# A change to a kernel

A Trainium2 kernel in raw Bass. Each change is traced through the code before it is run; then its result is given, and at the end why.

## The inputs

From the reference program:

~~~python
kernel_name = 'mk_seq_preln_d2_jaxref_r4_515e0a'
~~~

The reference program's inputs, by name, type and shape:

~~~text
L0_attn_x: float32 [4, 1024, 256]
L0_attn_W_in: float32 [256, 1024]
L0_attn_W_A: float32 [512, 16]
L0_attn_W_B: float32 [512, 16]
L0_attn_W_C: float32 [512, 16]
L0_attn_W_out: float32 [512, 256]
L0_attn_norm_w: float32 [512]
L0_ffn_gate_w: float32 [8, 256]
L0_ffn_gate_b: float32 [8]
L0_ffn_w1: float32 [8, 256, 512]
L0_ffn_b1: float32 [8, 512]
L0_ffn_w2: float32 [8, 512, 256]
L0_ffn_b2: float32 [8, 256]
L1_attn_W_qkv: float32 [768, 256]
L1_attn_W_o: float32 [256, 256]
L1_ffn_Wr: float32 [256, 16]
L1_ffn_Wg: float32 [16, 256, 128]
L1_ffn_Wu: float32 [16, 256, 128]
L1_ffn_Wd: float32 [16, 128, 256]
L1_ffn_Sg: float32 [256, 256]
L1_ffn_Su: float32 [256, 256]
L1_ffn_Sd: float32 [256, 256]
~~~

## The kernel

This version passes the check below. Parts that the changes do not touch are left out, as marked.

~~~python
import concourse.bass as bass
from concourse import mybir
from contextlib import ExitStack
FP32 = mybir.dt.float32
FP32R = mybir.dt.float32r
BF16 = mybir.dt.bfloat16
U32 = mybir.dt.uint32
ALU = mybir.AluOpType
ACT = mybir.ActivationFunctionType
AXX = mybir.AxisListType.X
P = 128
H = P // 2
BATCH, SEQ, DM = 4, 1024, 256
TOK = BATCH * SEQ
NT = TOK // P
TPB = SEQ // P
KD = DM // P
LN_EPS = 1e-5
DI, NS = 512, 16
KI = DI // P
NH, HD = 16, 16
RMS_EPS = 1.1920929e-07
class Chain:
    def __init__(self, eng, sem, per_tile):
        self.eng, self.sem, self.per, self.k, self.base = eng, sem, per_tile, 0, 0
    def at(self, t):
        assert self.k in (0, self.per), (self.k, self.per)
        self.base, self.k = t * self.per, 0
    def step(self, ins):
        ins.then_inc(self.sem, 1)
        self.k += 1
        return ins
    def wait(self):
        self.eng.wait_ge(self.sem, self.base + self.k)
    def link(self, ins):
        self.step(ins)
        self.wait()
# ... lines 38 to 42 left out
def wait(eng, sem, value):
    if not isinstance(value, int) or value > 0:
        eng.wait_ge(sem, value)
# ... lines 46 to 49 left out
def interleaved(eng, tiles, steps, unroll=2):
    lags = max(lag for lag, _ in steps)
    first = -(-(lags + 2) // unroll) * unroll
    def at(tau):
        for lag, step in steps:
            if 0 <= tau - lag < tiles:
                step(tau - lag, (tau - lag) // unroll, (tau - lag) % unroll)
# ... lines 57 to 67 left out
    c["ident"] = ident = sb("ident", [P, P])
# ... lines 69 to 109 left out
CAP = TOK + P
G = 2
NG = NT // G
def front(nc, sb, pb, sem, c, x_in, w_in_dram, w_abc_dram, w_out_dram, norm_w_dram, x1_dram, w_gate_dram, gate_b_dram,
          gathered, kept, E, fetch):
    ident, mhalf, one, neg_one, causal4 = c["ident"], c["mhalf"], c["one"], c["neg_one"], c["causal4"]
# ... lines 116 to 119 left out
    n_list = 2 * NT + E - 1
    prob_all, tile_list = kept["prob"], kept["tiles"]
    best_all, pos_f_all, moved = kept["best_at"], kept["pos_f"], kept["moved"]
# ... lines 123 to 128 left out
    x_t = sb("x_t", [P, 3, B4, DM])
# ... lines 130 to 132 left out
    rstd = sb("rstd", [P, B4])
    xn = sb("xn", [P, B4, DM])
    xnt = sb("xnt", [P, 2, KD, P])
# ... lines 136 to 169 left out
    total = sb("total", [P, B4])
    inv = sb("inv", [P, B4])
    best = sb("best", [P, B4, 8])
    best_at = sb("best_at", [P, B4, 8], U32)
# ... lines 174 to 179 left out
    pos_f = sb("pos_f", [P, B4, 2])
    pos = sb("pos", [P, 2, B4, 2], U32)
    experts = kept["experts"]
    zeros = sb("zeros", [P, DM])
    earlier = sb("earlier", [P, P], BF16)
    all_ones = sb("all_ones", [P, P], BF16)
    region = sb("region", [P, E])
    count = sb("count", [P, E])
    count_i = sb("count_i", [P, E], U32)
    n_tiles = sb("n_tiles", [P, E])
    one_e = sb("one_e", [P, E])
    end = sb("end", [P, E])
# ... lines 192 to 198 left out
    ps_y = pb("ps_y", [P, KI, P])
# ... lines 200 to 209 left out
    w_in_loaded, w_abc_loaded, w_out_loaded, w_gate_loaded, w_steps, zeroed, set_up = (sem("p_" + n) for n in (
        "w_in_loaded", "w_abc_loaded", "w_out_loaded", "w_gate_loaded", "w_steps", "zeroed", "set_up"))
    x_loaded = [sem(f"p_x_loaded{s}") for s in range(3)]
# ... lines 213 to 229 left out
    scattered = c["moved"]["r0_scattered"]
# ... lines 231 to 238 left out
    def live(ch):
        return 0 <= ch < C
    with nc.Block() as block:
        @block.sync
        def _(sp):
            def load(ch):
                wait(sp, x1_ready, B4 * (ch - 2))
                sp.dma_start(x_t[:, ch % 3], chunk(x_in, ch)).then_inc(x_loaded[ch % 3], 16)
            def store(ch):
                sp.wait_ge(x1_ready, B4 * (ch + 1))
                sp.dma_start(chunk(x1_dram, ch), x1[:, ch % 2]).then_inc(x1_stored[ch % 2], 16)
# ... lines 250 to 283 left out
            def gate(k, b):
                n = B4 * k + b
                pool.wait_ge(gated_ready, n + 1)
                pool.wait_ge(sig_ready, 2 * n + 2)
                nc.gpsimd.tensor_tensor(xi[:, k % 2, b, :], xi[:, k % 2, b, :], sig_z[:, n % 2, :],
                                        ALU.mult).then_inc(xi_ready, 1)
# ... lines 290 to 369 left out
            def gate(k, b):
                n = B4 * k + b
                dve.wait_ge(sig_ready, 2 * n + 1)
                wait(dve, st_done, k - 1)
                nc.vector.tensor_tensor(xi[:, k % 2, b, :], ps_h[0][:], sig_a[:, n % 2, :], ALU.mult).then_inc(gated_ready, 1)
# ... lines 375 to 704 left out
        def _(pe):
# ... lines 706 to 932 left out
            pe.wait_ge(entry_ready, 2)
            for i in range(2):
# ... lines 935 to 941 stand in the diff
    blocks, w_down, b_down = down
# ... lines 943 to 953 stand in the diff
    ps_x = pb(name + "ps_x", [P, KD, P])
    ps_h = [pb(f"{name}ps_h{s}", [P, width]) for s in range(2)]
    ps_ht = [pb(f"{name}ps_ht{s}", [P, blocks, P]) for s in range(2)]
    ps_y = [pb(f"{name}ps_y{s}", [P, DM]) for s in range(2)]
    x_loaded = [sem(f"{name}x_loaded{s}") for s in range(RING)]
    stored = [sem(f"{name}stored{s}") for s in range(RING)]
    xt_done, xt_ready, h_done, sig_ready, gated, h_ready, ht_done, ht_ready, y_done, y_ready = (sem(name + n) for n in (
# ... lines 961 to 966 left out
    def live(t):
        return 0 <= t < n_list
    with nc.Block() as block:
        @block.sync
        def _(sp):
            row = {}
            def load(t):
# ... lines 974 to 982 stand in the diff
            def look_up(t):
                expert.update(enumerate(entries(pe, t, 0, E - 1), t))
            def turn_x(t):
                pe.wait_ge(x_loaded[t % RING], 16 * (t // RING) + 16)
# ... lines 987 to 990 left out
            def go_up(t):
                pe.wait_ge(xt_ready, t + 1)
                wait(pe, h_ready, t - 1)
                for j in range(KD):
                    last = nc.tensor.matmul(ps_h[t % 2][:], xt[:, t % 2, j, :], w_up[:, j, bass.ts(expert[t], width)],
                                            start=(j == 0), stop=(j == KD - 1))
                last.then_inc(h_done, 1)
# ... lines 998 to 1003 left out
            def go_down(t):
                pe.wait_ge(ht_ready, t + 1)
                wait(pe, y_ready, t - 1)
                for j in range(blocks):
                    last = nc.tensor.matmul(ps_y[t % 2][:], ht[:, t % 2, j, :], w_down[:, j, bass.ts(expert[t], DM)],
                                            start=(j == 0), stop=(j == blocks - 1))
                last.then_inc(y_done, 1)
# ... lines 1011 to 1024 left out
        def _(dve):
            expert = {}
            def hide(t):
# ... lines 1028 to 1031 left out
                if relu:
                    nc.vector.tensor_tensor(h[:, t % 2, :], ps_h[t % 2][:], b_up[:, bass.ts(expert[t], width)], ALU.add).then_inc(h_ready, 1)
                else:
                    dve.wait_ge(sig_ready, t + 1)
                    nc.vector.tensor_tensor(act_g[:, t % 2, :], ps_h[t % 2][:, 0:hidden], sig[:, t % 2, :], ALU.mult).then_inc(gated, 1)
                    dve.wait_ge(gated, t + 1)
                    nc.vector.tensor_tensor(h[:, t % 2, :], ps_h[t % 2][:, hidden:2 * hidden], act_g[:, t % 2, :], ALU.mult).then_inc(h_ready, 1)
            def finish(t):
                dve.wait_ge(y_done, t + 1)
                wait(dve, stored[t % RING], 16 * (t // RING))
                if b_down is not None:
# ... lines 1043 to 1051 stand in the diff
                    finish(i - 3)
        @block.scalar
        def _(act):
            def copy_x(t):
                act.wait_ge(xt_done, t + 1)
                wait(act, h_done, t - 1)
                nc.scalar.activation(xt[:, t % 2], ps_x[:], ACT.Copy).then_inc(xt_ready, 1)
            def sigmoid(t):
                act.wait_ge(h_done, t + 1)
                wait(act, gated, t - 1)
                nc.scalar.activation(sig[:, t % 2, :], ps_h[t % 2][:, 0:hidden], ACT.Sigmoid).then_inc(sig_ready, 1)
            def copy_h(t):
                act.wait_ge(ht_done, t + 1)
                wait(act, y_done, t - 1)
                nc.scalar.activation(ht[:, t % 2], ps_ht[t % 2][:], ACT.Relu if relu else ACT.Copy).then_inc(ht_ready, 1)
            def store(t):
                act.wait_ge(y_ready, t + 1)
                act.dma_start(outputs[t * P:(t + 1) * P, :], y[:, t % RING, :]).then_inc(stored[t % RING], 16)
            for i in range(n_list + 4):
                if live(i):
                    copy_x(i)
                if not relu and live(i - 1):
# ... lines 1074 to 1083 stand in the diff
    TG = J * P
    groups = NT // J
    QK = 2 * DM
# ... lines 1087 to 1092 left out
    turn = sb("d_turn", [P, 2, SEQ])
    x_t = sb("d_x", [P, 2, J, DM])
    ye = sb("d_ye", [P, 2, J, 2, DM])
# ... lines 1096 to 1100 left out
    rstd = sb("d_rstd", [P, J])
    bias = sb("d_bias", [P, J])
    xn = sb("d_xn", [P, J, DM])
    xnt = sb("d_xnt", [P, KD, TG])
# ... lines 1105 to 1109 left out
    ps_xnt = pb("d_ps_xnt", [P, KD, TG])
# ... lines 1111 to 1119 left out
    x_loaded = [sem(f"d_x_loaded{s}") for s in range(2)]
    gathered = c["moved"]["d_gathered"]
# ... lines 1122 to 1126 left out
    def turned(g, n, part):
        first = part * QK + n // 2 * DM
        return qkt_dram[first:first + DM, bass.ts(g, TG)].rearrange("(h e i) t -> e h i t", e=2, i=HI)[n % 2]
    def live(g):
        return 0 <= g < groups
    with nc.Block() as block:
        @block.sync
        def _(sp):
            def load(g):
                wait(sp, x2_ready, J * (g - 1))
                sp.dma_start(x_t[:, g % 2], rows(x_dram, g)).then_inc(x_loaded[g % 2], 16)
# ... lines 1138 to 1165 left out
        def _(pool):
# ... lines 1167 to 1352 left out
QW = 2 * P
# ... lines 1354 to 1362 left out
def attention(nc, sb, pb, sem, c, q_first, k_first, first_loaded, qkt_dram, v_dram, heads_dram, inv_dram, fetch):
    ident = c["ident"]
    pairs = BATCH * PAIRS
    NC = TPB
    VR = HD + 1
    KS = 4 * HD
    STC = 4 * P
    area = sum((NC - kc) * P for kc in range(NC))
    NST = area // STC
# ... lines 1372 to 1387 left out
    HALF = NC // 2
# ... lines 1389 to 1397 left out
    region = {(kc, h): (max(kc, HALF * h) * P, (HALF * (h + 1) - max(kc, HALF * h)) * P)
              for kc in range(NC) for h in range(kc // HALF, 2)}
    order = [[(0, 0)], [(0, 1)], [(1, 1)], [(2, 1)], [(3, 1)], [(4, 1)], [(1, 0), (3, 0)], [(2, 0), (6, 1)], [(5, 1), (7, 1)]]
    chunks, place, diagonals = [], {}, []
# ... lines 1402 to 1431 left out
    filled, set_up = sem("t_filled"), sem("t_set_up")
    qk_loaded = [first_loaded] + [sem(f"t_qk_loaded{s}") for s in range(1, RINGQ)]
    row_loaded = [sem(f"t_row_loaded{s}") for s in range(RINGQ)]
    stored = [sem(f"t_stored{s}") for s in range(2)]
# ... lines 1436 to 1438 left out
    ring = []
# ... lines 1440 to 1450 left out
    def live(p):
        return 0 <= p < pairs
    with nc.Block() as block:
        @block.sync
        def _(sp):
            def load(p):
                wait(sp, st_done, NX * (p - RINGQ) + NX)
                load_heads(sp, p, qs[p % RINGQ], ks[p % RINGQ], qkt_dram, qk_loaded[p % RINGQ])
# ... lines 1459 to 1468 left out
            def store(p):
                sp.wait_ge(att_ready, p + 1)
                sp.dma_start(heads_dram[p], att[:, p % 2, :]).then_inc(stored[p % 2], 16)
# ... lines 1472 to 1535 left out
        def _(dve):
            nc.vector.memset(row_max[:], 0.0).then_inc(filled, 1)
            nc.vector.memset(ks[0][KS:P].bitcast(FP32), 1.0).then_inc(filled, 1)
            nc.vector.memset(ps_o[:], 0.0).then_inc(filled, 1)
            dve.wait_ge(set_up, 1)
            for p in range(pairs):
                wait(dve, maxt_done, p - 1)
                for x, (head, qc, k0, keys) in enumerate(row_pieces[p % 2]):
                    dve.wait_ge(s_done, NP * p + x + 1)
                    at = head * NC + qc
                    final = k0 + keys == (qc + 1) * P
                    if k0:
                        dve.wait_ge(piece_ready, NP * p + x - 1)
                    floor = first_max[:, p % 2, at:at + 1] if k0 else -3.0e38
                    to = (row_max if final else first_max)[:, p % 2, at:at + 1]
                    masks = later[:, STC + P - keys:] if final else later[:, 0:keys]
                    nc.vector.tensor_tensor_reduce(out=seen[:, (NP * p + x) % (RS + 1), 0:keys], in0=bank_of(p, x)[:, 0:keys], in1=masks, scale=1.0,
                                                   scalar=floor, op0=ALU.add, op1=ALU.max, accum_out=to).then_inc(piece_ready, 1)
            dve.wait_ge(sums_loaded, 16 * (BATCH - 1))
            nc.vector.reciprocal(sums, sums).then_inc(inv_ready, 1)
        @block.scalar
        def _(act):
# ... lines 1558 to 1562 left out
            def exponentials(p, i):
# ... lines 1564 to 1566 left out
                base = (i % NST) * STC
                nc.scalar.activation(probs[:, p % 2, i // NST, base:base + STC], ps_st[(NX * p + i) % RT][:], ACT.Exp,
                                     scale=HD ** -0.5).then_inc(exp_ready, 1)
# ... lines 1570 to 1586 left out
        def _(pe):
# ... lines 1588 to 1618 left out
            def average(p, r):
# ... lines 1620 to 1622 left out
                steps = [lane[r] for lane in lanes]
# ... lines 1624 to 1627 left out
                for g, (head, kc, q0, width, col) in enumerate(steps):
                    _, at, first = place[kc, q0 // STC]
# ... lines 1630 to 1640 left out
            for step in range(LAST):
# ... lines 1642 to 1651 left out
                        piece(p, x)
                if j in avg_at and live(q - 1):
# ... lines 1654 to 1659 stand in the diff
    return inv_dram[b * PAIRS:(b + 1) * PAIRS].rearrange("p w (c q) -> (p w c) q", q=P)
def back(nc, sb, pb, sem, c, E, heads_dram, inv_dram, res_dram, gathered, w_o_dram, w_gate_dram, total, xnt,
# ... lines 1662 to 1668 stand in the diff
    w_gate = sb("k_w_gate", [P, KD, E])
    sums = sb("k_sums", [P, P])
    inv = sb("k_inv", [P, P])
# ... lines 1672 to 1674 left out
    res = sb("k_res", [P, R, G, DM])
    stats = sb("k_stats", [P, G, 6])
    mean_var = sb("k_mean_var", [P, 2, G, 2])
# ... lines 1678 to 1684 stand in the diff
    both = sb("k_both", [P, G + 1, E], BF16)
    free_row = sb("k_free_row", [P, E])
    row = sb("k_row", [P, G, E])
# ... lines 1688 to 1694 stand in the diff
    count = sb("k_count", [P, E])
    count_i = sb("k_count_i", [P, E], U32)
    n_tiles = sb("k_n_tiles", [P, E])
    one_e = sb("k_one_e", [P, E])
    end = sb("k_end", [P, E])
# ... lines 1700 to 1706 left out
    ps_xnt = [pb(f"k_ps_xnt{s}", [P, KD, G * P]) for s in range(2)]
# ... lines 1708 to 1712 left out
    (w_o_loaded, w_loaded, sums_loaded, inv_ready, inv_stored, set_up, scaled_ready, wo_done, x_ready, ln_steps, var_ready,
     rstd_ready, bias_ready, xn_ready, xt_done, xt_ready, logits_done,
     logits_taken, best_ready, top_steps, both_ready, rank_done, row_ready, place_steps, pos_ready, shifted_ready,
     exp_ready, list_steps, entry_ready, list_done, list_ready, padded) = (sem("n_" + n) for n in (
        "w_o_loaded", "w_loaded", "sums_loaded", "inv_ready", "inv_stored", "set_up", "scaled_ready", "wo_done", "x_ready",
        "ln_steps", "var_ready", "rstd_ready", "bias_ready", "xn_ready", "xt_done", "xt_ready", "logits_done", "logits_taken", "best_ready", "top_steps", "both_ready", "rank_done",
        "row_ready", "place_steps", "pos_ready", "shifted_ready", "exp_ready", "list_steps", "entry_ready", "list_done",
# ... lines 1720 to 1725 stand in the diff
        @block.sync
        def _(sp):
            def load(g):
                s, batch, w = g % R, g // 4, g % 4
                if g == NG - 4:
                    sp.wait_ge(inv_stored, 16)
                wait(sp, x_ready, g - R + 1)
                pairs = slice(batch * PAIRS, (batch + 1) * PAIRS)
                for kd, part in ((0, 3 - w), (1, w)):
                    cols = slice(kd * QW, (kd + 1) * QW)
                    sp.dma_start(headst[:, s, kd, :], heads_dram[pairs, part * 32:part * 32 + HD, cols]).then_inc(x_loaded[s], 16)
                    sp.dma_start(inv_t[:, s, kd, :], inv_dram[pairs, part:part + 1, cols]
                                 .broadcast_to([PAIRS, HD, QW])).then_inc(x_loaded[s], 16)
                sp.dma_start(res[:, s], res_dram[g * G * P:(g + 1) * G * P, :].rearrange("(j p) n -> p j n", p=P)).then_inc(x_loaded[s], 16)
# ... lines 1740 to 1743 left out
            for g in range(3, NG):
                if g == 7:
# ... lines 1746 to 1752 stand in the diff
            for e0 in range(0, E, 4):
                rows = nc.values_load_multi_w_load_instructions(
                    pad_row[0:1, e0:e0 + 4], engines=[sp.engine], min_val=0, max_val=(E - 1) * CAP + TOK,
                    skip_runtime_bounds_check_because="a row is a region's start and a count of at most all tokens")[1]
                for at in rows:
                    sp.dma_start(gathered[bass.ds(at, P), :], zeros[:]).then_inc(padded, 16)
            sp.wait_ge(padded, 32 * E)
        @block.gpsimd
        def _(pool):
            for tile, value in ((zeros, 0.0), (one_e, 1.0), (earlier, 1.0), (all_ones, 1.0), (both, 0.0)):
                nc.gpsimd.memset(tile[:], value).then_inc(set_up, 1)
            for tile, step, n in ((experts, 1, E), (free_row, CAP, E), (region, CAP, E)):
                nc.gpsimd.iota(tile[:], pattern=[[step, n]], base=0, channel_multiplier=0,
# ... lines 1766 to 1772 stand in the diff
                pool.wait_ge(var_ready, g + 1)
                wait(pool, xn_ready, G * (g - 1))
                nc.gpsimd.tensor_tensor(rstd[:, g % 2], var_eps[:, g % 2], mhalf[:, 0:G], ALU.pow).then_inc(rstd_ready, 1)
# ... lines 1776 to 1785 stand in the diff
                if live(tick):
                    rsqrt(tick)
                if live(tick - 3):
                    scatter(tick - 3, 1)
            for s in range(X):
                pool.wait_ge(scattered[s], 32 * G * len(range(s, NG, X)))
        @block.vector
        def _(dve):
# ... lines 1794 to 1796 left out
            def invert():
                dve.wait_ge(sums_loaded, 16)
                nc.vector.reciprocal(inv[:], sums[:]).then_inc(inv_ready, 1)
            def scale(g):
# ... lines 1801 to 1841 left out
            def place(g):
# ... lines 1843 to 1849 left out
                place_chain.link(nc.vector.tensor_tensor(hot_row[:], hot[:], row[:].unsqueeze(2).broadcast_to([P, G, 2, E]), ALU.mult))
                place_chain.link(nc.vector.reduce_sum(pos_f_all[:, g * G:(g + 1) * G, :], hot_row[:], AXX))
# ... lines 1852 to 1858 stand in the diff
                    measure(tick)
                if live(tick - 2):
# ... lines 1861 to 1867 left out
                if tick == NG + 1:
                    nc.vector.tensor_tensor(soft[:], logits[:], best[:, :, 0:1].broadcast_to([P, NT, E]), ALU.subtract).then_inc(shifted_ready, 1)
# ... lines 1870 to 1876 stand in the diff
            chain.link(nc.vector.tensor_tensor(count[:], free_row[:], region[:], ALU.subtract))
            chain.link(nc.vector.tensor_scalar(count_i[:], count[:], float(P - 1), None, ALU.add))
# ... lines 1879 to 1883 left out
            chain.link(nc.vector.tensor_tensor(passed[:, 1], passed[:, 0], room[:], ALU.mult))
            chain.link(nc.vector.reduce_sum(sums_of[:], passed[:], AXX))
# ... lines 1886 to 1893 stand in the diff
        @block.scalar
        def _(act):
            for kd in range(KD):
                act.dma_start(w_o[:, kd, :], w_o_dram.rearrange("(u e) n -> u e n", e=2 * HD)[:, kd * HD:(kd + 1) * HD, :]).then_inc(w_o_loaded, 16)
            act.dma_start(w_gate[:], w_gate_dram.rearrange("(k p) n -> p k n", p=P)).then_inc(w_loaded, 16)
            def normalise(g):
                act.wait_ge(bias_ready, g + 1)
# ... lines 1901 to 1908 stand in the diff
            for g in range(NG):
                if g == 2:
                    fetch(act)
                normalise(g)
                copy_x(g)
            act.wait_ge(shifted_ready, 2)
            nc.scalar.activation(soft[:], soft[:], ACT.Exp).then_inc(exp_ready, 1)
            nc.scalar.activation(soft_best[:], soft_best[:], ACT.Exp).then_inc(exp_ready, 1)
            act.wait_ge(exp_ready, 2)
        @block.tensor
        def _(pe):
# ... lines 1920 to 1927 left out
            def turn_x(g):
                wait(pe, xt_ready, g - 1)
# ... lines 1930 to 1936 stand in the diff
                wait(pe, logits_taken, g)
                for j in range(G):
# ... lines 1939 to 1963 left out
            for i in range(2):
                last = nc.tensor.matmul(ps_list[0:1, i, :], entry[:, i:i + 1], ident[:], start=True, stop=True)
# ... lines 1966 to 1975 stand in the diff
    ht = sb("f_ht", [P, 2, FB, G * P])
# ... lines 1977 to 2069 stand in the diff
    H0, F1 = w1.shape[2], w_d.shape[1]
    flat = lambda a: a.rearrange("b t m -> (b t) m")
    def scratch(name, shape):
        return nc.dram_tensor(name, shape, FP32).ap()
# ... lines 2074 to 2084 left out
        sb = lambda n, s, d=FP32: own.enter_context(nc.sbuf_tensor(name + n, s, d))
        return {"E": E, "pos": sb("pos_all", [P, NT, 2], U32), "prob": sb("prob_all", [P, NT, 2]),
                "tiles": sb("tile_list", [1, 2, 2 * NT + E - 1], U32), "best_at": sb("best_all", [P, NT, 2]),
                "pos_f": sb("pos_f_all", [P, NT, 2]), "moved": sb("moved", [P, E]), "shift": sb("shift", [P, NT, 2]),
                "experts": sb("experts", [P, E])}
    x1_dram, x2_dram, v_dram = (scratch(n, [TOK, DM]) for n in ("x1_dram", "x2_dram", "v_dram"))
# ... lines 2091 to 2098 stand in the diff
        moe0_loaded, moe1_loaded, first_loaded = sem("moe0_loaded"), sem("moe1_loaded"), sem("t_qk_loaded0")
        ahead = ExitStack()
        x_in = flat(x)
        with ExitStack() as first:
            early = lambda n, s, d=FP32: first.enter_context(nc.sbuf_tensor(n, s, d))
            c = constants(nc, keep, early, sem)
            c["moved"] = {n: [sem(f"{n}{s}") for s in range(2)] for n in ("r0_scattered", "d_gathered", "r1_scattered", "f_gathered")}
            kept = router_keep(first, "r0_", E0)
            with ExitStack() as weights:
                wsb = lambda n, s, d=FP32: weights.enter_context(nc.sbuf_tensor(n, s, d))
# ... lines 2109 to 2118 left out
        with nc.Block() as block:
            @block.gpsimd
            def _(pool):
                pool.sem_clear(range(min(used), max(used) + 1))
        wsb = lambda n, s, d=FP32: whole.enter_context(nc.sbuf_tensor(n, s, d))
        wgu_sb = wsb("wgu_sb", [P, KD, E1 * 2 * F1])
        phase(attention, c, q_first, k_first, first_loaded, qkt_dram, v_dram, headst_dram, inv_dram,
              lambda eng: load_moe1_up(eng, moe1_loaded, wgu_sb, w_gu))
        ahead.close()
# ... lines 2128 to 2142 stand in the diff
    here, picks = kept["here"][:], kept["best_at"][:].rearrange("p t i -> p (t i)")
    if i == 5:
        steps.at(0)
        steps.step(nc.vector.tensor_tensor(here, kept["experts"][:].unsqueeze(1).broadcast_to([P, 2 * NT, E]),
                                           picks.unsqueeze(2).broadcast_to([P, 2 * NT, E]), ALU.is_equal))
    if i == 7:
        steps.wait()
        steps.step(nc.vector.tensor_tensor(here, here, kept["moved"][:].unsqueeze(1).broadcast_to([P, 2 * NT, E]), ALU.mult))
    if i == 9:
        steps.wait()
        steps.step(nc.vector.reduce_sum(kept["shift"][:].rearrange("p t i -> p (t i)"), here, AXX))
    if i == 11:
# ... lines 2155 to 2167 stand in the diff
    for j in range(KD):
        eng.dma_start(w1_sb[:, j, :].rearrange("p (e h) -> p e h", h=H0),
                     w1[:, j * P:(j + 1) * P, :].rearrange("e p h -> p e h")).then_inc(loaded, 16)
    for j in range(H0 // P):
        eng.dma_start(w2_sb[:, j, :].rearrange("p (e h) -> p e h", h=DM),
                     w2[:, j * P:(j + 1) * P, :].rearrange("e p h -> p e h")).then_inc(loaded, 16)
    for dst, src in ((b1_sb, b1), (b2_sb, b2)):
        eng.dma_start(dst[:], src.rearrange("e h -> (e h)").partition_broadcast(P)).then_inc(loaded, 16)
    return 16 * (KD + H0 // P + 2)
def load_shared(eng, weights, sg, su, sd):
    w_up, w_down, loaded = weights
    FS = sg.shape[1]
    eng.dma_start(w_up[:, :, 0:FS], sg.rearrange("(k p) n -> p k n", p=P)).then_inc(loaded, 16)
# ... lines 2181 to 2216 left out
    for i, (shape, dtype) in enumerate(_OUTS):
# ... lines 2218 to 2221 left out
~~~

## The check

Each version is built for the chip and then run in the instruction-level simulator with its race detector on. The run must end, and the outputs must be finite and agree with the reference within bounds. A version can fail by a data race, a semaphore race, a deadlock, NaN or inf, wrong values, a read of memory that it has not written, or a refusal by the build. The simulator fills memory that was never written with NaN and refuses most reads of bytes that still belong to an earlier tile. The race detector takes semaphore waits and drains, with what follows from them, as order. Queue order serves between TensorE's matmuls and transposes, except in the row-tile case below; on another engine it does not order a compute instruction's write after an earlier compute instruction's read, whatever the distance. It also counts as data races, when nothing orders them, two engines on one PSUM bank and 32-partition quadrant, reads included; two matmuls from different row tiles of one tiling mode into one bank and quadrant; and two Pool instructions in which different Q7 cores both read or both write the same 16 partitions, the cores being counted from each operand's start partition. A wait on an engine's compute instruction covers its earlier compute instructions. Most reads of SBUF or PSUM bytes last written under another tensor's name are refused, padding included.

## Change 1, to the kernel above

~~~diff
--- before.py
+++ after.py
@@ -935,7 +935,7 @@
                 last = nc.tensor.matmul(ps_list[0:1, i, :], entry[:, i:i + 1], ident[:], start=True, stop=True)
             last.then_inc(list_done, 1)
 RING = 6
-def run_experts(nc, sb, pb, sem, c, name, E, gathered, outputs, kept, up, down, weights, late):
+def run_experts(nc, sb, pb, sem, c, name, E, gathered, outputs, kept, up, down, weights, late, by_row=False):
     ident = c["ident"]
     n_list = 2 * NT + E - 1
     width, w_up, b_up = up
@@ -943,11 +943,14 @@
     hidden = blocks * P
     relu = b_up is not None
     tiles = kept["tiles"]
-    x_t = sb(name + "x_t", [P, RING, DM])
+    x_t = sb(name + "x_t", [P, RING, gathered.shape[1]])
     xt = sb(name + "xt", [P, 2, KD, P])
     h = sb(name + "h", [P, 2, hidden])
     ht = sb(name + "ht", [P, 2, blocks, P])
     y = sb(name + "y", [P, RING, DM])
+    if by_row:
+        place, spare = sb(name + "place", [P, n_list], U32), sb(name + "spare", [P, n_list])
+        place_taken, spare_ready = sem(name + "place_taken"), sem(name + "spare_ready")
     if not relu:
         sig = sb(name + "sig", [P, 2, hidden])
         act_g = sb(name + "act_g", [P, 2, hidden])
@@ -974,9 +977,25 @@
                 if t % 4 == 0:
                     row.update(enumerate(entries(sp, t, 1, E * CAP + (E - 1) * P), t))
                 wait(sp, xt_done, t - RING + 1)
+                if by_row:
+                    wait(sp, place_taken, t - RING + 1)
                 sp.dma_start(x_t[:, t % RING, :], gathered[bass.ds(row[t], P), :]).then_inc(x_loaded[t % RING], 16)
             for t in range(n_list):
                 load(t)
+        if by_row:
+            @block.gpsimd
+            def _(pool):
+                def send(t):
+                    pool.wait_ge(place_taken, t + 1)
+                    pool.wait_ge(y_ready, t + 1)
+                    nc.gpsimd.indirect_dma_start(out=outputs[:, :], out_offset=bass.IndirectOffsetOnAxis(ap=place[:, t:t + 1], axis=0),
+                                                 in_=y[:, t % RING, :], in_offset=None).then_inc(stored[t % RING], 16)
+                nc.gpsimd.iota(spare[:], pattern=[[P, n_list]], base=2 * TOK, channel_multiplier=1,
+                               allow_small_or_imprecise_dtypes=True).then_inc(spare_ready, 1)
+                for t in range(n_list):
+                    send(t)
+                for s in range(RING):
+                    pool.wait_ge(stored[s], 16 * len(range(s, n_list, RING)))
         @block.tensor
         def _(pe):
             expert = {}
@@ -1043,9 +1062,16 @@
                     nc.vector.tensor_tensor(y[:, t % RING, :], ps_y[t % 2][:], b_down[:, bass.ts(expert[t], DM)], ALU.add).then_inc(y_ready, 1)
                 else:
                     nc.vector.tensor_copy(y[:, t % RING, :], ps_y[t % 2][:]).then_inc(y_ready, 1)
+            def take_place(t):
+                dve.wait_ge(x_loaded[t % RING], 16 * (t // RING) + 16)
+                nc.vector.tensor_tensor(place[:, t:t + 1], x_t[:, t % RING, DM:DM + 1], spare[:, t:t + 1], ALU.min).then_inc(place_taken, 1)
             dve.wait_ge(*weights)
+            if by_row:
+                dve.wait_ge(spare_ready, 1)
             for i in range(n_list + 3):
                 late(dve, i)
+                if by_row and live(i - 1):
+                    take_place(i - 1)
                 if live(i - 1):
                     hide(i - 1)
                 if live(i - 3):
@@ -1074,10 +1100,11 @@
                     sigmoid(i - 1)
                 if live(i - 2):
                     copy_h(i - 2)
-                if live(i - 4):
+                if not by_row and live(i - 4):
                     store(i - 4)
-            for s in range(RING):
-                act.wait_ge(stored[s], 16 * len(range(s, n_list, RING)))
+            if not by_row:
+                for s in range(RING):
+                    act.wait_ge(stored[s], 16 * len(range(s, n_list, RING)))
 def project_qkv(nc, sb, pb, sem, c, x_dram, outputs, kept, sum_dram, w_qkv_dram, rope_dram, qkt_dram, v_dram, fetch):
     ident, mhalf = c["ident"], c["mhalf"]
     J = 4
@@ -1654,6 +1681,7 @@
                     for r in avg_at[j]:
                         average(q - 1, r)
 FS = 256
+SHARED_BACK = 0
 def sums_of_batch(heads_dram, b):
     return heads_dram[b * PAIRS:(b + 1) * PAIRS].rearrange("p (w r) (c q) -> (p w) r c q", r=32, q=P)[:, HD]
 def inverse_of_batch(inv_dram, b):
@@ -1662,7 +1690,7 @@
          kept, fetch):
     ident, mhalf = c["ident"], c["mhalf"]
     tile_list, best, soft, soft_best = kept["tiles"], kept["best"], kept["soft"], kept["soft_best"]
-    best_all, pos_f_all, moved = kept["best_at"], kept["pos_f"], kept["moved"]
+    best_all, pos_f_all = kept["best_at"], kept["pos_f"]
     n_list = 2 * NT + E - 1
     R, X = 3, 5
     w_o = sb("k_w_o", [P, KD, DM])
@@ -1678,7 +1706,8 @@
     var_eps = sb("k_var_eps", [P, 2, G])
     rstd = sb("k_rstd", [P, 2, G])
     bias = sb("k_bias", [P, 2, G])
-    xn = sb("k_xn", [P, X, G, DM])
+    xn = sb("k_xn", [P, X, G, 2, DM + 1])
+    token = sb("k_token", [P, NT, 2])
     logits = sb("k_logits", [P, NT, E])
     best_at = sb("k_best_at", [P, G, 8], U32)
     hot = sb("k_hot", [P, G, 2, E])
@@ -1688,7 +1717,7 @@
     hot_row = sb("k_hot_row", [P, G, 2, E])
     pos = sb("k_pos", [P, NT, 2], U32)
     experts = kept["experts"]
-    zeros = sb("k_zeros", [P, DM])
+    zeros = sb("k_zeros", [P, DM + 1])
     earlier = sb("k_earlier", [P, P], BF16)
     all_ones = sb("k_all_ones", [P, P], BF16)
     region = sb("k_region", [P, E])
@@ -1720,6 +1749,7 @@
         "list_ready", "padded"))
     x_loaded = [sem(f"n_x_loaded{s}") for s in range(R)]
     scattered = [sem(f"n_scattered{s}") for s in range(X)]
+    places_written, spare_written = sem("n_places_written"), sem("n_spare_written")
     def live(g):
         return 0 <= g < NG
     with nc.Block() as block:
@@ -1746,7 +1776,8 @@
                     sp.wait_ge(inv_ready, 1)
                     sp.dma_start(inverse_of_batch(inv_dram, BATCH - 1), inv[:]).then_inc(inv_stored, 16)
                 load(g)
-            sp.wait_ge(set_up, 10)
+            sp.wait_ge(set_up, 11)
+            sp.wait_ge(spare_written, 1)
             for e in range(E):
                 sp.dma_start(gathered[E * CAP + e * P:E * CAP + (e + 1) * P, :], zeros[:]).then_inc(padded, 16)
             sp.wait_ge(list_ready, 1)
@@ -1766,7 +1797,10 @@
                                allow_small_or_imprecise_dtypes=True).then_inc(set_up, 1)
             nc.gpsimd.iota(place_no[:], pattern=[[0, 1]], base=0, channel_multiplier=1,
                            allow_small_or_imprecise_dtypes=True).then_inc(set_up, 1)
-            pool.wait_ge(set_up, 9)
+            nc.gpsimd.iota(token[:], pattern=[[P, NT], [TOK, 2]], base=0, channel_multiplier=1,
+                           allow_small_or_imprecise_dtypes=True).then_inc(set_up, 1)
+            pool.wait_ge(set_up, 10)
+            nc.gpsimd.memset(zeros[:, DM:DM + 1], float(4 * TOK)).then_inc(spare_written, 1)
             nc.gpsimd.affine_select(out=earlier[:], in_=earlier[:], compare_op=ALU.is_gt, fill=0.0, base=0,
                                     pattern=[[1, P]], channel_multiplier=-1).then_inc(set_up, 1)
             def rsqrt(g):
@@ -1776,10 +1810,11 @@
             def scatter(g, j):
                 if j == 0:
                     pool.wait_ge(pos_ready, g + 1)
+                    pool.wait_ge(places_written, g + 1)
                 for i in range(2):
                     nc.gpsimd.indirect_dma_start(
                         out=gathered[:, :], out_offset=bass.IndirectOffsetOnAxis(ap=pos[:, g * G + j, i:i + 1], axis=0),
-                        in_=xn[:, g % X, j, :], in_offset=None).then_inc(scattered[g % X], 16)
+                        in_=xn[:, g % X, j, i, :], in_offset=None).then_inc(scattered[g % X], 16)
             for tick in range(NG + 3):
                 if live(tick - 3):
                     scatter(tick - 3, 0)
@@ -1852,7 +1887,7 @@
                 nc.vector.tensor_copy(pos[:, g * G:(g + 1) * G, :], pos_f_all[:, g * G:(g + 1) * G, :]).then_inc(pos_ready, 1)
             scale(0)
             scale(1)
-            dve.wait_ge(set_up, 10)
+            dve.wait_ge(set_up, 11)
             for tick in range(NG + 2):
                 if live(tick):
                     add_res(tick)
@@ -1870,7 +1905,7 @@
                     nc.vector.tensor_tensor(soft_best[:], best[:, :, 0:2], best[:, :, 0:1].broadcast_to([P, NT, 2]), ALU.subtract).then_inc(shifted_ready, 1)
                 if live(tick - 2):
                     place(tick - 2)
-            chain = Chain(dve, list_steps, 11)
+            chain = Chain(dve, list_steps, 9)
             chain.at(0)
             dve.wait_ge(row_ready, 2 * NG)
             nc.vector.tensor_copy(pad_row[:], free_row[0:1, :]).then_inc(list_ready, 1)
@@ -1886,8 +1921,6 @@
             nc.vector.tensor_scalar(entry[:, 0:1], sums_of[:, 0:1], float(E - 1), None, ALU.min).then_inc(entry_ready, 1)
             nc.vector.scalar_tensor_tensor(out=entry[:, 1:2], in0=place_no[:], scalar=float(P), in1=sums_of[:, 1:2], op0=ALU.mult,
                                            op1=ALU.add).then_inc(entry_ready, 1)
-            chain.link(nc.vector.tensor_tensor(moved[:], end[:], n_tiles[:], ALU.subtract))
-            chain.link(nc.vector.scalar_tensor_tensor(out=moved[:], in0=moved[:], scalar=float(P), in1=region[:], op0=ALU.mult, op1=ALU.subtract))
             dve.wait_ge(list_done, 1)
             nc.vector.tensor_copy(tile_list[:], ps_list[0:1, :, 0:n_list]).then_inc(list_ready, 1)
             dve.wait_ge(list_ready, 2)
@@ -1901,8 +1934,11 @@
                 if g >= X:
                     act.wait_ge(scattered[g % X], 32 * G * (g // X))
                 for j in range(G):
-                    nc.scalar.activation(xn[:, g % X, j, :], total[:, g * G + j, :], ACT.Identity, bias=bias[:, g % 2, j:j + 1],
-                                         scale=rstd[:, g % 2, j:j + 1]).then_inc(xn_ready, 1)
+                    nc.scalar.activation(xn[:, g % X, j, :, 0:DM], total[:, g * G + j, :].unsqueeze(1).broadcast_to([P, 2, DM]), ACT.Identity,
+                                         bias=bias[:, g % 2, j:j + 1], scale=rstd[:, g % 2, j:j + 1]).then_inc(xn_ready, 1)
+                if g == 0:
+                    act.wait_ge(set_up, 11)
+                nc.scalar.activation(xn[:, g % X, :, :, DM], token[:, g * G:(g + 1) * G, :], ACT.Copy).then_inc(places_written, 1)
             def copy_x(g):
                 act.wait_ge(xt_done, g + 1)
                 nc.scalar.activation(xnt[:, :, g * G * P:(g + 1) * G * P], ps_xnt[g % 2][:], ACT.Copy).then_inc(xt_ready, 1)
@@ -1930,7 +1966,7 @@
                 for j in range(G):
                     pe.wait_ge(xn_ready, G * g + j + 1)
                     for kd in range(KD):
-                        last = nc.tensor.transpose(ps_xnt[g % 2][:, kd, j * P:(j + 1) * P], xn[:, g % X, j, kd * P:(kd + 1) * P], ident[:])
+                        last = nc.tensor.transpose(ps_xnt[g % 2][:, kd, j * P:(j + 1) * P], xn[:, g % X, j, 0, kd * P:(kd + 1) * P], ident[:])
                 last.then_inc(xt_done, 1)
             def weigh(g):
                 pe.wait_ge(xt_ready, g + 1)
@@ -1966,10 +2002,9 @@
             last.then_inc(list_done, 1)
 def finish(nc, sb, pb, sem, c, outputs, kept, total, xnt, weights, out_dram):
     w_up, w_down, w_loaded = weights
-    FS = w_up.shape[2] // 2
     FB = FS // P
-    R = 3
-    ye = sb("f_ye", [P, R, G, 2, DM])
+    R = 4
+    ye = sb("f_ye", [P, R, 2, G, DM])
     y = sb("f_y", [P, 2, G, DM])
     sig = sb("f_sig", [P, 2, FB, G * P])
     act_g = sb("f_act_g", [P, 2, FB, G * P])
@@ -1977,93 +2012,111 @@
     ps_g = [pb(f"f_ps_g{s}", [P, FB, G * P]) for s in range(2)]
     ps_u = [pb(f"f_ps_u{s}", [P, FB, G * P]) for s in range(2)]
     ps_y = [pb(f"f_ps_y{s}", [P, G, DM]) for s in range(2)]
-    g_done, u_done, y_done, sig_ready, gated, h_ready, one_added, two_added, y_ready = (sem("f_" + n) for n in (
-        "g_done", "u_done", "y_done", "sig_ready", "gated", "h_ready", "one_added", "two_added", "y_ready"))
-    gathered = [sem(f"f_came{s}") for s in range(R)]
+    g_done, u_done, y_done, sig_ready, gated, h_ready, one_added, two_added, summed = (sem("f_" + n) for n in (
+        "g_done", "u_done", "y_done", "sig_ready", "gated", "h_ready", "one_added", "two_added", "summed"))
+    loaded = [sem(f"f_loaded{s}") for s in range(R)]
     stored = [sem(f"f_stored{s}") for s in range(2)]
-    def live(g):
-        return 0 <= g < NG
+    NS = NG - SHARED_BACK
+    order = []
+    for k in range(NS + 1):
+        order += [k] if k < SHARED_BACK else []
+        order += [SHARED_BACK + k - 1] if k else []
+    turn = {g: q for q, g in enumerate(order)}
+    def live(k):
+        return 0 <= k < NS
     with nc.Block() as block:
-        @block.gpsimd
-        def _(pool):
-            for g in range(NG):
-                wait(pool, two_added, G * (g - R + 1))
-                for j in range(G):
-                    for i in range(2):
-                        nc.gpsimd.indirect_dma_start(
-                            out=ye[:, g % R, j, i, :], out_offset=None, in_=outputs[:, :],
-                            in_offset=bass.IndirectOffsetOnAxis(ap=kept["pos"][:, g * G + j, i:i + 1], axis=0)).then_inc(gathered[g % R], 16)
         @block.vector
         def _(dve):
-            def gate(g):
-                dve.wait_ge(sig_ready, g + 1)
-                nc.vector.tensor_tensor(act_g[:, g % 2], ps_g[g % 2][:], sig[:, g % 2], ALU.mult).then_inc(gated, 1)
-                dve.wait_ge(gated, g + 1)
-                dve.wait_ge(u_done, g + 1)
-                wait(dve, y_done, g - 1)
-                nc.vector.tensor_tensor(ht[:, g % 2], ps_u[g % 2][:], act_g[:, g % 2], ALU.mult).then_inc(h_ready, 1)
-            def combine(g):
-                dve.wait_ge(gathered[g % R], 32 * G * (g // R) + 32 * G)
+            def gate(k):
+                dve.wait_ge(sig_ready, k + 1)
+                nc.vector.tensor_tensor(act_g[:, k % 2], ps_g[k % 2][:], sig[:, k % 2], ALU.mult).then_inc(gated, 1)
+                dve.wait_ge(gated, k + 1)
+                dve.wait_ge(u_done, k + 1)
+                wait(dve, y_done, k - 1)
+                nc.vector.tensor_tensor(ht[:, k % 2], ps_u[k % 2][:], act_g[:, k % 2], ALU.mult).then_inc(h_ready, 1)
+            def add_up(g):
+                q = turn[g]
+                shared = g >= SHARED_BACK
+                dve.wait_ge(loaded[q % R], 32 * (q // R) + 32)
                 for j in range(G):
                     t = g * G + j
-                    nc.vector.scalar_tensor_tensor(out=total[:, t, :], in0=ye[:, g % R, j, 0, :], scalar=kept["prob"][:, t, 0:1],
+                    nc.vector.scalar_tensor_tensor(out=total[:, t, :], in0=ye[:, q % R, 0, j, :], scalar=kept["prob"][:, t, 0:1],
                                                    in1=total[:, t, :], op0=ALU.mult, op1=ALU.add).then_inc(one_added, 1)
+                wait(dve, stored[q % 2], 16 * (q // 2))
                 for j in range(G):
                     t = g * G + j
-                    dve.wait_ge(one_added, t + 1)
-                    nc.vector.scalar_tensor_tensor(out=total[:, t, :], in0=ye[:, g % R, j, 1, :], scalar=kept["prob"][:, t, 1:2],
-                                                   in1=total[:, t, :], op0=ALU.mult, op1=ALU.add).then_inc(two_added, 1)
-                dve.wait_ge(two_added, G * g + G)
-                dve.wait_ge(y_done, g + 1)
-                wait(dve, stored[g % 2], 16 * (g // 2))
-                nc.vector.tensor_tensor(y[:, g % 2], total[:, g * G:(g + 1) * G, :], ps_y[g % 2][:], ALU.add).then_inc(y_ready, 1)
-            for tick in range(NG + 1):
-                if live(tick):
-                    gate(tick)
-                if live(tick - 1):
-                    combine(tick - 1)
+                    dve.wait_ge(one_added, G * q + j + 1)
+                    nc.vector.scalar_tensor_tensor(out=total[:, t, :] if shared else y[:, q % 2, j, :], in0=ye[:, q % R, 1, j, :],
+                                                   scalar=kept["prob"][:, t, 1:2], in1=total[:, t, :], op0=ALU.mult, op1=ALU.add).then_inc(two_added, 1)
+                if shared:
+                    k = g - SHARED_BACK
+                    dve.wait_ge(two_added, G * q + G)
+                    dve.wait_ge(y_done, k + 1)
+                    nc.vector.tensor_tensor(y[:, q % 2], total[:, g * G:(g + 1) * G, :], ps_y[k % 2][:], ALU.add).then_inc(summed, 1)
+            for k in range(NS + 1):
+                if live(k):
+                    gate(k)
+                if k < SHARED_BACK:
+                    add_up(k)
+                if live(k - 1):
+                    add_up(SHARED_BACK + k - 1)
         @block.scalar
         def _(act):
-            for g in range(NG):
-                act.wait_ge(g_done, g + 1)
-                wait(act, gated, g - 1)
-                nc.scalar.activation(sig[:, g % 2], ps_g[g % 2][:], ACT.Sigmoid).then_inc(sig_ready, 1)
+            for k in range(NS):
+                act.wait_ge(g_done, k + 1)
+                wait(act, gated, k - 1)
+                nc.scalar.activation(sig[:, k % 2], ps_g[k % 2][:], ACT.Sigmoid).then_inc(sig_ready, 1)
         @block.sync
         def _(sp):
-            for g in range(NG):
-                sp.wait_ge(y_ready, g + 1)
-                sp.dma_start(out_dram[g * G * P:(g + 1) * G * P, :].rearrange("(j p) n -> p j n", p=P), y[:, g % 2]).then_inc(stored[g % 2], 16)
+            def load(q):
+                wait(sp, two_added, G * (q - R + 1))
+                for i in range(2):
+                    first = i * TOK + order[q] * G * P
+                    sp.dma_start(ye[:, q % R, i], outputs[first:first + G * P, :].rearrange("(j p) n -> p j n", p=P)).then_inc(loaded[q % R], 16)
+            def store(q):
+                g = order[q]
+                sp.wait_ge(two_added, G * q + G)
+                if g >= SHARED_BACK:
+                    sp.wait_ge(summed, g - SHARED_BACK + 1)
+                sp.dma_start(out_dram[g * G * P:(g + 1) * G * P, :].rearrange("(j p) n -> p j n", p=P), y[:, q % 2]).then_inc(stored[q % 2], 16)
+            for q in range(R):
+                load(q)
+            for q in range(NG):
+                if q + R < NG:
+                    load(q + R)
+                store(q)
             for s in range(2):
                 sp.wait_ge(stored[s], 16 * (NG // 2))
         @block.tensor
         def _(pe):
-            def go_up(g):
+            def go_up(k):
+                cols = slice((SHARED_BACK + k) * G * P, (SHARED_BACK + k + 1) * G * P)
                 for f in range(FB):
                     for kd in range(KD):
-                        last = nc.tensor.matmul(ps_g[g % 2][:, f, :], w_up[:, kd, f * P:(f + 1) * P],
-                                                xnt[:, kd, g * G * P:(g + 1) * G * P], start=(kd == 0), stop=(kd == KD - 1))
+                        last = nc.tensor.matmul(ps_g[k % 2][:, f, :], w_up[:, kd, f * P:(f + 1) * P],
+                                                xnt[:, kd, cols], start=(kd == 0), stop=(kd == KD - 1))
                 last.then_inc(g_done, 1)
-                wait(pe, h_ready, g - 1)
+                wait(pe, h_ready, k - 1)
                 for f in range(FB):
                     for kd in range(KD):
-                        last = nc.tensor.matmul(ps_u[g % 2][:, f, :], w_up[:, kd, FS + f * P:FS + (f + 1) * P],
-                                                xnt[:, kd, g * G * P:(g + 1) * G * P], start=(kd == 0), stop=(kd == KD - 1))
+                        last = nc.tensor.matmul(ps_u[k % 2][:, f, :], w_up[:, kd, FS + f * P:FS + (f + 1) * P],
+                                                xnt[:, kd, cols], start=(kd == 0), stop=(kd == KD - 1))
                 last.then_inc(u_done, 1)
-            def go_down(g):
-                pe.wait_ge(h_ready, g + 1)
-                wait(pe, y_ready, g - 1)
+            def go_down(k):
+                pe.wait_ge(h_ready, k + 1)
+                wait(pe, summed, k - 1)
                 for j in range(G):
                     for f in range(FB):
-                        last = nc.tensor.matmul(ps_y[g % 2][:, j, :], ht[:, g % 2, f, j * P:(j + 1) * P], w_down[:, f, :],
+                        last = nc.tensor.matmul(ps_y[k % 2][:, j, :], ht[:, k % 2, f, j * P:(j + 1) * P], w_down[:, f, :],
                                                 start=(f == 0), stop=(f == FB - 1))
                 last.then_inc(y_done, 1)
             pe.wait_ge(w_loaded, 48)
-            for tick in range(NG + 1):
-                if live(tick):
-                    wait(pe, gated, tick - 1)
-                    go_up(tick)
-                if live(tick - 1):
-                    go_down(tick - 1)
+            for k in range(NS + 1):
+                if live(k):
+                    wait(pe, gated, k - 1)
+                    go_up(k)
+                if live(k - 1):
+                    go_down(k - 1)
 def build(nc, x, w_in, w_abc, w_out, norm_w, gate_w, gate_b, w1, b1, w2, b2, w_qkv, w_o, rope, w_route, w_gu, w_d,
           sg, su, sd, out):
     E0, E1 = gate_w.shape[1], w_route.shape[1]
@@ -2091,8 +2144,8 @@
     headst_dram = scratch("headst_dram", [BATCH * PAIRS, P, 2 * QW])
     inv_dram = scratch("inv_dram", [BATCH * PAIRS, 4, 2 * QW])
     qkt_dram = scratch("qkt_dram", [4 * DM, TOK])
-    gathered = [scratch(f"gathered{i}_dram", [E * (CAP + P), DM]) for i, E in enumerate((E0, E1))]
-    outputs = [scratch(f"outputs{i}_dram", [(2 * NT + E - 1) * P, DM]) for i, E in enumerate((E0, E1))]
+    gathered = [scratch("gathered0_dram", [E0 * (CAP + P), DM]), scratch("gathered1_dram", [E1 * (CAP + P), DM + 1])]
+    outputs = [scratch("outputs0_dram", [(2 * NT + E0 - 1) * P, DM]), scratch("outputs1_dram", [2 * TOK + (2 * NT + E1 - 1) * P, DM])]
     with ExitStack() as whole:
         keep = lambda n, s, d=FP32: whole.enter_context(nc.sbuf_tensor(n, s, d))
         sem = lambda n: whole.enter_context(nc.semaphore(n))
@@ -2128,15 +2181,14 @@
         wd_sb = wsb("wd_sb", [P, F1 // P, E1 * DM])
         kept = router_keep(whole, "r1_", E1)
         kept.update(best=wsb("r1_best", [P, NT, 8]), soft=wsb("r1_soft", [P, NT, E1]), soft_best=wsb("r1_soft_best", [P, NT, 2]),
-                    sum=wsb("r1_soft_sum", [P, NT]), inv=wsb("r1_soft_inv", [P, NT]), here=wsb("r1_here", [P, 2 * NT, E1]),
-                    steps=Chain(nc.vector, sem("r1_settled"), 8))
+                    sum=wsb("r1_soft_sum", [P, NT]), inv=wsb("r1_soft_inv", [P, NT]), steps=Chain(nc.vector, sem("r1_settled"), 3))
         total = wsb("whole_sum", [P, NT, DM])
         xnt_all = wsb("xnt_all", [P, KD, TOK])
         shared = wsb("w_shared_up", [P, KD, 2 * sg.shape[1]]), wsb("w_shared_down", [P, sg.shape[1] // P, DM]), sem("shared_loaded")
         phase(back, c, E1, headst_dram, inv_dram, x2_dram, gathered[1], w_o, w_route, total, xnt_all, kept,
               lambda eng: (load_moe1_down(eng, moe1_loaded, wd_sb, w_d), load_shared(eng, shared, sg, su, sd)))
         phase(run_experts, c, "m1_", E1, gathered[1], outputs[1], kept, (2 * F1, wgu_sb, None), (F1 // P, wd_sb, None),
-              (moe1_loaded, 16 * (KD + 1)), lambda dve, i: settle(dve, nc, kept, i))
+              (moe1_loaded, 16 * (KD + 1)), lambda dve, i: weights_of_choice(dve, nc, kept, i), by_row=True)
         phase(finish, c, outputs[1], kept, total, xnt_all, shared, flat(out))
 def settle(dve, nc, kept, i):
     steps, E = kept["steps"], kept["E"]
@@ -2155,13 +2207,18 @@
         steps.wait()
         steps.link(nc.vector.tensor_tensor(kept["shift"][:], kept["shift"][:], kept["pos_f"][:], ALU.add))
         steps.step(nc.vector.tensor_copy(kept["pos"][:], kept["shift"][:]))
-    if i == 13 and "soft" in kept:
+    if i == 13:
+        steps.wait()
+def weights_of_choice(dve, nc, kept, i):
+    steps = kept["steps"]
+    if i == 5:
+        steps.at(0)
         steps.step(nc.vector.reduce_sum(kept["sum"][:], kept["soft"][:], AXX))
-    if i == 15 and "soft" in kept:
+    if i == 7:
         steps.wait()
         steps.link(nc.vector.reciprocal(kept["inv"][:], kept["sum"][:]))
         steps.step(nc.vector.tensor_tensor(kept["prob"][:], kept["soft_best"][:], kept["inv"][:].unsqueeze(2).broadcast_to([P, NT, 2]), ALU.mult))
-    if i == 17:
+    if i == 9:
         steps.wait()
 def load_moe0(eng, loaded, w1_sb, w1, w2_sb, w2, b1_sb, b1, b2_sb, b2):
     H0 = w1.shape[2]
~~~

### Trace

1. Hunks in order.
- `run_experts` gains `by_row`; `x_t` widens to 257 columns for m1; new `place` (U32), `spare`, `place_taken`, `spare_ready`; `load` waits on `place_taken`.
- New Pool block: iota into `spare`, indirect scatter of `y` on `stored`; DVE `take_place`; the ScalarE `store` and its final waits go when `by_row`.
- `SHARED_BACK = 0`; `back` drops `moved`; `xn` becomes [P,5,2,2,257]; new `token`; `zeros` 257 wide; `places_written`, `spare_written`.
- `set_up` waits 10→11, 9→10; iota into `token`; memset of `zeros[:, DM]`; scatter reads `xn[..., i, :]`.
- `chain` 11→9, two links removed; `normalise` writes two copies and column DM; the transpose reads copy 0.
- `finish`: R=4, plain loads into `ye`, `y_ready` replaced by `summed`.
- `gathered1` 257 wide, `outputs1` grows by 2·TOK rows; `weights_of_choice` with a chain of 3 replaces `settle` for m1.

2. `set_up` in `back`. Five memsets, three iotas, `place_no` and `token` give 10; `affine_select` gives 11. All increments come from Pool. `pool.wait_ge(set_up, 10)` lies between the full memset of `zeros` and the memset of column 256, so that double write is ordered. That memset increments `spare_written`, leaving the count at 11, which SP, DVE and ScalarE (at g == 0, before the first read of `token`) wait for. SP also waits `spare_written` 1 before the padding DMAs. The left-out PE lines may hold a `set_up` wait; it is not printed. The memset and `affine_select` are consecutive Pool writes with no wait, on different tensors; both start at partition 0, so each core writes its own 16 partitions in both and the different-core rule is not met.

3. Index values. `token[p,t,i] = p + 128t + 4096i`, 0..8191, exact in fp32. Padding rows carry 16384. `spare[p,t] = 8192 + 128t + p`, at most 8192 + 128·n_list − 1, the last row of `outputs1`. n_list = 63 + E1. Could `spare` exceed 16384 so that `min` picks 16384? At t ≥ 64, which exists once E1 ≥ 2, `spare` = 8192 + 8192 + p ≥ 16384, and `min` gives 16384 for every padding row of those tiles. Row 16384 is inside `outputs1` (its size is 8192 + 128·(63+E1) > 16384), so the access is in bounds, but the index repeats.

4. Following the repeat. At t = 64, `spare[0,64]` = 16384 and all other partitions have larger values, so each padding row of tile 64 gets index 16384; likewise tiles 65 to n_list−1. The list has `2*NT + E - 1` places: real tiles number at least 64, with a partly filled last tile per expert, the rest pointing at zero tiles. So the tiles from 64 on hold padding rows: with E1 ≥ 4 (the loop `range(0, E, 4)`), tiles 64, 65, 66 exist. The last expert's final tile and any unused places fall there. Total padding is 128·(E−1) rows; only if the number of real tiles reaches the maximum are the late tiles mostly full, and even then the last one is partial.

The Trainium skill, "DMA: Bandwidth & Descriptors", says indices must be unique within one indirect scatter; a repeated row keeps one writer's data. Row 16384 is never read: `finish` reads rows `i*TOK + g*256`, below 8192. The values are therefore unaffected.

5. Are the writes to row 16384 ordered across tiles? `send(t)` waits only `place_taken` t+1 and `y_ready` t+1. `y_ready` t+1 follows `wait(dve, stored[t % RING], 16 * (t // RING))`, which covers scatters up to t−6 only (earlier `finish` calls cover the other slots, also six back). Scatter 65 is thus ordered after scatter 59, not after scatter 64. The same skill page states that two DMAs on one queue are not ordered in their writes; only the completion semaphore orders them. If two tiles among 64..n_list−1 within five places of each other both hold a padding row, two DMAs write DRAM row 16384 with nothing between them. Counting: places from the real-tile count up to n_list−1 are all padding, and the last real tile is partial unless its count is a multiple of 128. Real tiles = Σ⌈count/128⌉, about 64 + E/2; unused places about E/2 − 1, plus the partial tile before them. For E1 = 8 that is tiles 68–70 unused and 67 partial: several DMAs on one row. The left-out list lines decide which rows unused places load; `zeros` is the only padding printed, and a repeat of a real tile would repeat real indices instead. Either way a write-after-write on DRAM remains.

6. Ring of `x_t` and `place`. `take_place(t)` waits `x_loaded[t%6]` ≥ 16(t//6)+16; `load(t)` for t=6 waits `xt_done` 1 and `place_taken` 1, so both readers of slot 0 are done. `place[:, t]` is written once, read after `place_taken` t+1. No cycle: `take_place(t)` needs only load t. `y` slot reuse keeps the `stored` wait; final counts match one scatter of 16 per t. The PE read of `x_t` is left out.

7. `xn` in `back`. The columns 0:256 and column 256 are disjoint; both writes follow `act.wait_ge(scattered[g % X], 32*G*(g // X))`, 64 per use, matching four scatters. Scatter waits `places_written` g+1, the last ScalarE write of `normalise(g)`, covering the earlier ones. Each row's 257 elements are all written. Growth: 5·2·2·257·4 = 20560 bytes against 10240, less the removed `r1_here`; the total cannot be formed.

8. Chains. 11 − 2 = 9 steps, and `at(0)` is called with k = 0. `weights_of_choice`: step, link, step = 3, each read preceded by `steps.wait()`; `prob` is complete at i = 9. `kept["pos"]` and `moved` are no longer read for r1.

9. `finish`. `order` = 0..15, q = g = k. `loaded[q%4]` gains 32 per load; wait 32(q//4)+32. `load(q+4)` waits `two_added` 2(q+1), freeing `ye`; load 4 needs only `add_up(0)`. `add_up(q)` waits `stored[q%2]` 16(q//2): for q=2 this needs `store(0)`, issued after `load(4)`, and `load(6)`, which needs `add_up(2)`, comes after `store(1)`. No cycle. `go_down(k)` waits `summed` k−1 before rewriting `ps_y`. FS is the global 256; FB = 2. Rows 0..8191 are each written once by the scatter, as every token has two places.

10. Weighing. Counts and slot reuse close. The fault found is the clamp at 16384 in `take_place`, which sends padding rows of tiles 64 and later to one DRAM row from scatters that no wait orders. Outputs would be right, so the outcome rests on the detector following indirect destinations by row. If it tracked the whole tensor, all neighbouring scatters would conflict, which the existing scatters into `gathered` argue against. The forecast is a data race on `outputs1_dram` row 16384; a pass is the alternative should indirect writes go untracked.

Verdict before the run: it fails with a data race (chance of passing: 35 in 100).

### Result

The version failed with a data race.

~~~text
RaceCondition: Single-core race (core 0)
WRITE(outputs1_dram) without proper synchronization with prior op WRITE(outputs1_dram) that updates m1_stored3 to 192, but this WRITE only waited on m1_stored3 >= 176 since its last clear or decrement (4 increments before that are not counted). Both are SDMA packets (numbered per (queue, engine) ring, over the whole run, in the order their producers registered them): prior is packets on SWDGE queue 0 (qPoolDynamic) engines 0,1,2,3,4,5,6,7,8,9,10,11,12,13,14,15 (#261 on engine 0); current is packets on SWDGE queue 0 (qPoolDynamic) engines 8,9,10,11,12,13,14,15 (#263 on engine 0): the two DMAs s [cut]
Prior Instruction I-25304 :  PL DMACopy out=[dt.float32@outputs1_dram_set:[[256, 18304], [1, 256]]] in=[dt.float32@m1_y_set+768:[[1536, 128], [1, 256]], dt.uint32@m1_place_set+69:[[79, 128], [1, 1]], R[Pool_last_index_25302]] queue=qPoolDynamic mode=Copy oob_is_err=True cce_op=AluOpType.bypass single_packet=False ant_dge_precooked=False  update:S[m1_stored3]+=16
Current Instruction I-25314 :  PL DMACopy out=[dt.float32@outputs1_dram_set:[[256, 18304], [1, 256]]] in=[dt.float32@m1_y_set+1280:[[1536, 128], [1, 256]], dt.uint32@m1_place_set+71:[[79, 128], [1, 1]], R[Pool_last_index_25312]] queue=qPoolDynamic mode=Copy oob_is_err=True cce_op=AluOpType.bypass single_packet=False ant_dge_precooked=False  update:S[m1_stored5]+=16
~~~

## Trying a fix

Steps 3 to 5 found it: `m1_place` columns 69 and 71 (slots 3 and 5, unordered) share `outputs1_dram` row 16384; the message's second half is cut. The padding mark must exceed every `spare` value, 18303 at most with 18304 rows, so that `min` returns unique rows.

~~~diff
--- before.py
+++ after.py
@@ -1801,5 +1801,5 @@
                            allow_small_or_imprecise_dtypes=True).then_inc(set_up, 1)
             pool.wait_ge(set_up, 10)
-            nc.gpsimd.memset(zeros[:, DM:DM + 1], float(4 * TOK)).then_inc(spare_written, 1)
+            nc.gpsimd.memset(zeros[:, DM:DM + 1], float(2 * TOK + n_list * P)).then_inc(spare_written, 1)
             nc.gpsimd.affine_select(out=earlier[:], in_=earlier[:], compare_op=ALU.is_gt, fill=0.0, base=0,
                                     pattern=[[1, P]], channel_multiplier=-1).then_inc(set_up, 1)
~~~

The mark becomes 18304, one above the largest `spare`, and is exact in fp32. Each padding row then goes to its own row from 8192 to 18303, while token rows stay below 8192, so no two scatters share a row. No wait, count or space changes. The remaining risk is a fault behind the race, in the last tiles or in `finish`, whose waits closed when traced, or a left-out list line that makes unused places load real rows. Chance of passing: 88 in 100.

The patched version passed the check.

The run confirms the cure for the check: the scatters of tiles 64 to 78 no longer share a row, and no other fault showed; the patched version was not run on a chip. It adds no wait and gives up no part of the change. “must exceed every `spare` value” asks one too many: with a mark equal to 18303, `min` would return the same rows. No other printed place needs the mend.

## Why change 1 failed

The rule that decides is the one that step 5 takes from the Trainium skill, "DMA: Bandwidth & Descriptors": two DMAs on one queue are not ordered in their writes by the queue; the completion semaphore orders them, and here no wait on it lies between the two scatters. Before the change, `store(t)` wrote `outputs[t * P:(t + 1) * P, :]`, separate rows for each tile, so a wait on the store six tiles back was enough for `y` and no order between neighbours was needed. By the code, `finish` reads only rows below 8192.

On a chip. Only the checker objects to this; by the code and the pages no harm to the result on a chip follows (not run).

The trace in hindsight. Step 3 found the clamp at 16384 and step 5 showed that `send(t)` is ordered only after scatter t−6; these decided it.

The example in step 5 assumed E1 = 8; the message gives n_list = 79, so E1 = 16 and the clamped tiles are 64 to 78. Steps 4 and 5 rested on left-out list lines for what unused places load. Steps 2, 6 and 7 left a PE wait, the PE read of `x_t` and the SBUF total open; the patched version, which differs in one constant, settles these for the simulator. The two runs together settle the doubt of step 10: indirect destinations are tracked, and scatters to distinct rows are not flagged.

Two side claims are too strong, and neither decided the run. The “only if” of step 4 fails when the last expert holds many tokens: its full tiles can then fill most of the late places with fewer real tiles than the maximum. Step 6 says that `take_place(t)` needs only load t, but in the DVE program it also stands behind `hide(t - 1)` and `finish(t - 3)`; of tile t these need only its load, `turn_x(t)` and `copy_x(t)`, not `take_place(t)`, so they close no cycle.

To carry over. When a scatter index is formed as `min` of a sentinel and a per-tile spare row, compute the largest spare value at the last tile and check that the sentinel is not below it. Otherwise padding rows can share one destination, within one DMA or across DMAs that the ring's waits do not order.
